# A change to a kernel

A Trainium2 kernel in raw Bass. Each change is traced through the code before it is run; then its result is given, and at the end why.

## The inputs

From the reference program:

~~~python
kernel_name = 'mk_dlrm_tower_d1_rec_r8_4e80d6'
~~~

The reference program's inputs, by name, type and shape:

~~~text
dense_ctx: float32 [512, 16]
ids: int32 [512, 39]
tbl_0: float32 [1000, 16]
tbl_1: float32 [125000, 16]
tbl_2: float32 [125000, 16]
tbl_3: float32 [1250, 16]
tbl_4: float32 [12500, 16]
tbl_5: float32 [12500, 16]
tbl_6: float32 [12500, 16]
tbl_7: float32 [1000, 16]
tbl_8: float32 [12500, 16]
tbl_9: float32 [1000, 16]
tbl_10: float32 [1000, 16]
tbl_11: float32 [12500, 16]
tbl_12: float32 [125000, 16]
tbl_13: float32 [1000, 16]
tbl_14: float32 [12500, 16]
tbl_15: float32 [1250, 16]
tbl_16: float32 [125000, 16]
tbl_17: float32 [1250, 16]
tbl_18: float32 [1000, 16]
tbl_19: float32 [1000, 16]
tbl_20: float32 [12500, 16]
tbl_21: float32 [1000, 16]
tbl_22: float32 [1250, 16]
tbl_23: float32 [1250, 16]
tbl_24: float32 [125000, 16]
tbl_25: float32 [1250, 16]
tbl_26: float32 [1000, 16]
tbl_27: float32 [12500, 16]
tbl_28: float32 [1250, 16]
tbl_29: float32 [1000, 16]
tbl_30: float32 [12500, 16]
tbl_31: float32 [1000, 16]
tbl_32: float32 [1250, 16]
tbl_33: float32 [12500, 16]
tbl_34: float32 [125000, 16]
tbl_35: float32 [125000, 16]
tbl_36: float32 [1250, 16]
tbl_37: float32 [1000, 16]
tbl_38: float32 [1250, 16]
W_top1: float32 [400, 512]
b_top1: float32 [512]
W_top2: float32 [512, 256]
b_top2: float32 [256]
W_top3: float32 [256, 1]
L0_rec_f0: float32 [1521, 128]
L0_rec_f1: float32 [4992, 128]
L0_rec_f2: float32 [4992, 128]
~~~

## The kernel

This version passes the check below.

~~~python
from contextlib import ExitStack
import concourse.bass as bass
from concourse import mybir
F32 = mybir.dt.float32
F32R = mybir.dt.float32r
I32 = mybir.dt.int32
ALU = mybir.AluOpType
ACT = mybir.ActivationFunctionType
AX = mybir.AxisListType
B, F, D = 512, 39, 16
M = 128
BB = 32
NBLK = B // BB
COLS = BB * D
TILES = 4
TB = BB // TILES
SHIFTS = (F + 1) // 2
SPT = 3
L0T = -(-SHIFTS // SPT)
ROWS = SPT * F
FPC = 4
CH = -(-F // FPC)
GF = 4
NG = -(-F // GF)
FX = F + 1
PATTERN = ["adaadadaad", "adaadadaad", "adaadadaad", "adaadadaad"]
DIRECT = 2
D_RING, A_RING, P_RING = 2, 3, 4
D_OFF = [sum(p.count("d") for p in PATTERN[:t]) for t in range(TILES + 1)]
A_OFF = [sum(p.count("a") for p in PATTERN[:t]) for t in range(TILES + 1)]
ND, NA = D_OFF[TILES], A_OFF[TILES]
assert ND % D_RING == 0 and NA % A_RING == 0
P_OFF = [A_OFF[t] - DIRECT * t for t in range(TILES + 1)]
NP = P_OFF[TILES]
assert NP % P_RING == 0
ADD_OFF = [P_OFF[t] - t for t in range(TILES + 1)]
NADD = ADD_OFF[TILES]
Z0_AT = {(0, 0): [2], (0, 2): [3], (0, 3): [4], (1, 1): [5], (1, 2): [6]}
L0_AT = {(0, 6): 0, (0, 8): 1, (1, 1): 2, (1, 4): 3, (1, 7): 4, (2, 0): 6, (2, 3): 5}
Z0_AT_FIRST = {(0, 2): [0], (0, 3): [1, 2], (1, 1): [3, 4], (1, 2): [5], (1, 3): [6]}
L0_AT_FIRST = {(1, 2): 0, (1, 4): 1, (1, 6): 2, (1, 9): 3, (2, 1): 4, (2, 2): 6, (2, 4): 5}
WARMING = 3
SPLIT = [2, 3, 4, 5]
ON_POOL = SPLIT[0]
L0_END = 5
NS = len(SPLIT)
ZL_POOL_AT = (0, 1)
ZL_POOL_AT_FIRST = (1, 0)
ZH_AT = {(0, 3): 2, (0, 5): 3, (1, 0): 4, (1, 2): 5}
ZL_AT = {(0, 3): 3, (1, 0): 4, (1, 3): 5}
ZH_AT_FIRST = {(1, 1): 2, (1, 3): 3, (1, 4): 4, (1, 5): 5}
ZL_AT_FIRST = {(1, 2): 3, (1, 3): 4, (2, 0): 5}
assert all(sorted(at.values()) == SPLIT for at in (ZH_AT, ZH_AT_FIRST))
CUR0_AT, SUM_AT = (2, 3), (2, 3)
HIGH_AT = {(2, 4): 0, (3, 0): 1, (3, 2): 2}
SCALARS_AT = {(2, 5): 0, (3, 1): 1, (3, 3): 2}
LOW_AT = {(2, 3): 0, (3, 1): 1, (3, 2): 2}
EARLY_Z0_AT = {(3, 2): 0, (3, 3): 1}
FIRST_PIECES = [(0, 1), (1, 3), (3, 5), (5, L0T)]
GATHERS_AT = [0, 4, 3, 3]
GATHERS_AT_FIRST = [0, 0, 5, 5]
LAST = BB * (F - FPC * (CH - 1))
assert BB * FPC == 128 and SHIFTS % FPC == 0
SCR_DMAS, LOAD_DMAS = 3, 4
W2_EARLY = 28
W2_CHUNK, W2_RING = 7, 3
W2_CHUNKS = [(f, min(f + W2_CHUNK, F)) for f in range(0, F, W2_CHUNK)]
W2_AHEAD = 3
L2_RING = 4
assert W2_EARLY % W2_CHUNK == 0 and W2_RING * W2_CHUNK * M + L2_RING * B <= F * M
def on_pool(f):
    return f % 4 == 3
def turn(f, pool):
    return sum(on_pool(i) == pool for i in range(f + 1))
def adds_before_free(p):
    t = max(t for t in range(TILES) if P_OFF[t] <= p)
    return ADD_OFF[t] + max(p - P_OFF[t], 1)
def starts(b):
    return isinstance(b, int) and b == 0
def build(nc, tables, ids, w0a, w0b, w1, w2, wt1, bt1, wt2, bt2, wt3, dense, mask, ident, out):
    scratch = nc.dram_tensor("x0_rows", (F + SHIFTS, BB, D), F32, kind="Internal").ap()
    scr_rows = scratch.rearrange("f b d -> f (b d)")
    H1T, H2T = wt1.shape[1] // 128, wt2.shape[1] // 128
    with ExitStack() as ctx:
        def sb(name, shape, dt=F32):
            return ctx.enter_context(nc.sbuf_tensor(name, shape, dt))
        def sem(name):
            return ctx.enter_context(nc.semaphore(name))
        w1h = sb("w1h", [128, F * M], F32R)
        w1l = sb("w1l", [128, F * M], F32R)
        w0s = sb("w0s", [128, L0T, M])
        wt1_sb = sb("wt1_sb", [128, 4, H1T * 128])
        w0h = sb("w0h", [128, NS * M], F32R)
        w0l = sb("w0l", [128, NS * M], F32R)
        wt3_sb = sb("wt3_sb", [128, H2T])
        bt1_sb = sb("bt1_sb", [128, H1T])
        bt2_sb = sb("bt2_sb", [128, H2T])
        mask_sb = sb("mask_sb", [128, TB])
        ident_sb = sb("ident_sb", [128, ROWS])
        ids_sb = sb("ids_sb", [128, (NBLK + 1) * CH], I32)
        base_sb = ids_sb[:, NBLK * CH:(NBLK + 1) * CH]
        idx = sb("idx", [128, CH], I32)
        idx_first = sb("idx_first", [128, 2, CH], I32)
        emb = sb("emb", [128, CH, D])
        emb_first = sb("emb_first", [128, 2, CH, D])
        x0t = sb("x0t", [128, COLS])
        pairs = sb("pairs", [128, L0T, COLS])
        z0h = sb("z0h", [128, NS * COLS], F32R)
        z0l = sb("z0l", [128, NS * COLS], F32R)
        x1f = sb("x1f", [128, COLS])
        x1h = sb("x1h", [128, COLS], F32R)
        x1l = sb("x1l", [128, COLS], F32R)
        x0c = sb("x0c", [128, TILES, FX])
        prods = sb("prods", [128, P_RING, GF * M])
        parts = sb("parts", [128, 2, 2 + DIRECT, GF * M])
        cur1 = sb("cur1", [128, 2, M])
        x0d = sb("x0d", [128, 2, TB, FX])
        gram = sb("gram", [128, FX, B])
        s0 = sb("s0", [128, B])
        graw = gram[:, :, :].rearrange("p f b -> p (f b)")
        w1raw = graw[:, 0:F * M]
        w0braw = graw[:, F * M:F * M + L0T * M].rearrange("p (t m) -> p t m", m=M)
        w2early = pairs[:, :, :].rearrange("p t n -> p (t n)")
        w2late = prods[:, :, :].rearrange("p k n -> p (k n)")[:, 0:(F - W2_EARLY) * M]
        h1 = prods[:, 0:H1T, :]
        h2 = parts[:, 0, 0:H2T, :]
        wt2_sb = parts[:, 1, 0:H1T * H2T * 128 // B, :].rearrange("p a n -> p (a n)").rearrange("p (k n) -> p k n", k=H1T)
        dense_sb = x0t[0:16, :]
        s2 = x1f
        y_sb = s0[0:1, :]
        def w2_slot(w, i):
            at = M * W2_CHUNK * (i % W2_RING)
            return w[:, at:at + M * (W2_CHUNKS[i][1] - W2_CHUNKS[i][0])]
        def gram_slot(w, f):
            at = M * W2_CHUNK * W2_RING + B * (f % L2_RING)
            return w[:, at:at + B]
        def w2_part(a, b):
            if b <= W2_EARLY:
                return w2early[:, M * a:M * b]
            return w2late[:, M * (a - W2_EARLY):M * (b - W2_EARLY)]
        psd = [ctx.enter_context(nc.psum_tensor(f"psd{i}", [128, 512], F32)) for i in range(D_RING)]
        psa = [ctx.enter_context(nc.psum_tensor(f"psa{i}", [128, 512], F32)) for i in range(A_RING)]
        ps0 = ctx.enter_context(nc.psum_tensor("ps0", [128, 512], F32))
        pst = ctx.enter_context(nc.psum_tensor("pst", [128, 512], F32))
        psg = ctx.enter_context(nc.psum_tensor("psg", [128, 512], F32))
        ids_in, w0_in, w1_in, const_in, mlp_in, wt2_in, w2a_in, w2b_in = (
            sem(n) for n in ("ids_in", "w0_in", "w1_in", "const_in", "mlp_in", "wt2_in", "w2a_in", "w2b_in"))
        w0_summed = sem("w0_summed")
        w1h_ready = sem("w1h_ready")
        w1l_ready = sem("w1l_ready")
        ones_ready = sem("ones_ready")
        idx_ready = sem("idx_ready")
        gathered_first = [sem(f"gathered_first{i}") for i in range(2)]
        gathered = sem("gathered")
        scr_written = sem("scr_written")
        loaded = sem("loaded")
        loaded_first = [sem(f"loaded_first{i}") for i in range(len(FIRST_PIECES) - 1)]
        z0_ready = sem("z0_ready")
        w0h_ready = sem("w0h_ready")
        w0l_ready = sem("w0l_ready")
        z0h_ready = sem("z0h_ready")
        z0l_ready = sem("z0l_ready")
        z0l_pool = sem("z0l_pool")
        l0_done = sem("l0_done")
        tr_done = sem("tr_done")
        x1f_ready = sem("x1f_ready")
        x1h_ready = sem("x1h_ready")
        x1l_ready = sem("x1l_ready")
        x0c_ready = sem("x0c_ready")
        y_d = sem("y_d")
        y_a = sem("y_a")
        acc_steps = sem("acc_steps")
        act_prods = sem("act_prods")
        pool_adds = sem("pool_adds")
        c1_ready = sem("c1_ready")
        x0d_ready = sem("x0d_ready")
        g2_done = sem("g2_done")
        g2_copied = sem("g2_copied")
        w2h_ready = sem("w2h_ready")
        w2l_pool = sem("w2l_pool")
        w2l_dve = sem("w2l_dve")
        gh_ready = sem("gh_ready")
        gl_pool = sem("gl_pool")
        gl_dve = sem("gl_dve")
        l2_steps = sem("l2_steps")
        s2_ready = sem("s2_ready")
        h1_done = sem("h1_done")
        h1_ready = sem("h1_ready")
        h2_done = sem("h2_done")
        h2_ready = sem("h2_ready")
        y_done = sem("y_done")
        y_ready = sem("y_ready")
        stored = sem("stored")
        block = ctx.enter_context(nc.Block())
        @block.sync
        def _(sp):
            def rows_at(row, parts, n):
                return bass.AP(scr_rows.tensor, row * COLS, [[D, parts], [FPC * COLS, n], [1, D]])
            def rows_to_dram(b):
                src = emb
                if starts(b):
                    src = emb_first[:, 0, :, :]
                    sp.wait_ge(gathered_first[0], 16 * CH)
                elif isinstance(b, int) and b == 1:
                    src = emb_first[:, 1, :, :]
                    sp.wait_ge(gathered_first[1], 16 * CH)
                    sp.wait_ge(loaded, 16 * LOAD_DMAS)
                    for done in loaded_first:
                        sp.wait_ge(done, 16 * SPT)
                else:
                    sp.wait_ge(gathered, 16 * CH * (b - 1))
                    sp.wait_ge(loaded, 16 * LOAD_DMAS * b)
                sp.dma_start(rows_at(0, 128, CH - 1), src[:, 0:CH - 1, :]).then_inc(scr_written, 16)
                sp.dma_start(rows_at(FPC * (CH - 1), LAST, 1), src[0:LAST, CH - 1:CH, :]).then_inc(scr_written, 16)
                sp.dma_start(rows_at(F, 128, SHIFTS // FPC), src[:, 0:SHIFTS // FPC, :]).then_inc(scr_written, 16)
            def load_rows(b):
                sp.wait_ge(scr_written, 16 * SCR_DMAS * (b + 1))
                sp.wait_ge(l0_done, b)
                sp.wait_ge(tr_done, b)
                src = bass.AP(scr_rows.tensor, 0, [[0, SPT], [COLS, F], [1, COLS]])
                sp.dma_start(x0t[0:ROWS, :], src).then_inc(loaded, 16)
                for k in range(SPT):
                    n = len(range(k, SHIFTS, SPT))
                    src = bass.AP(scr_rows.tensor, k * COLS, [[COLS, F], [SPT * COLS, n], [1, COLS]])
                    sp.dma_start(pairs[F * k:F * k + F, 0:n, :], src).then_inc(loaded, 16)
            def load_first_rows():
                sp.wait_ge(scr_written, 16 * SCR_DMAS)
                src = bass.AP(scr_rows.tensor, 0, [[0, SPT], [COLS, F], [1, COLS]])
                sp.dma_start(x0t[0:ROWS, :], src).then_inc(loaded, 16)
                for (first, end), done in zip(FIRST_PIECES, [loaded, *loaded_first]):
                    for k in range(SPT):
                        n = min(end, len(range(k, SHIFTS, SPT))) - first
                        src = bass.AP(scr_rows.tensor, (k + SPT * first) * COLS, [[COLS, F], [SPT * COLS, n], [1, COLS]])
                        sp.dma_start(pairs[F * k:F * k + F, first:first + n, :], src).then_inc(done, 16)
            sp.dma_start(ids_sb[:, :], ids).then_inc(ids_in, 16)
            sp.dma_start(w0s[0:ROWS, :, :], w0a).then_inc(w0_in, 16)
            sp.dma_start(w0braw[F:ROWS, 0, :], w0b[F:ROWS, 0, :]).then_inc(w0_in, 16)
            sp.dma_start(w0braw[0:ROWS, 1:L0T, :], w0b[:, 1:L0T, :]).then_inc(w0_in, 16)
            sp.dma_start(w1raw.rearrange("g (f m) -> g f m", m=M), w1.rearrange("(f g) m -> g f m", g=128)).then_inc(w1_in, 16)
            rows_to_dram(0)
            load_first_rows()
            rows_to_dram(1)
            load_rows(1)
            rows_to_dram(2)
            load_rows(2)
            with sp.Fori(1, NBLK - 2) as b:
                rows_to_dram(b + 2)
                load_rows(b + 2)
            w2v = w2.rearrange("(f g) m -> g f m", g=128)
            sp.dma_start(wt1_sb[:, 0:3, :], wt1[0:384, :].rearrange("(k p) n -> p k n", p=128)).then_inc(mlp_in, 16)
            sp.dma_start(wt1_sb[0:16, 3, :], wt1[384:400, :]).then_inc(mlp_in, 16)
            sp.wait_ge(l0_done, NBLK)
            sp.dma_start(w2early.rearrange("g (f m) -> g f m", m=M), w2v[:, 0:W2_EARLY, :]).then_inc(w2a_in, 16)
            sp.wait_ge(tr_done, NBLK)
            sp.dma_start(dense_sb, dense).then_inc(mlp_in, 16)
            sp.wait_ge(pool_adds, NBLK * NADD)
            sp.dma_start(w2late.rearrange("g (f m) -> g f m", m=M), w2v[:, W2_EARLY:F, :]).then_inc(w2b_in, 16)
            sp.wait_ge(c1_ready, NBLK * TILES)
            sp.dma_start(wt2_sb, wt2.rearrange("(k p) n -> p k n", p=128)).then_inc(wt2_in, 16)
            sp.wait_ge(y_ready, 1)
            sp.dma_start(out.rearrange("b o -> o b"), y_sb[:, :]).then_inc(stored, 16)
            sp.wait_ge(stored, 16)
        @block.gpsimd
        def _(pool):
            def row_numbers(b, at):
                pool.wait_ge(scr_written, 16 * SCR_DMAS * b)
                pool.tensor_tensor(idx[:, :], ids_sb[:, at], base_sb, ALU.add).then_inc(idx_ready, 1)
            def gather(c):
                n = BB * min(FPC, F - FPC * c)
                pool.indirect_dma_start(emb[0:n, c, :], None, tables,
                                        bass.IndirectOffsetOnAxis(idx[0:n, c:c + 1], 0)).then_inc(gathered, 16)
            def block_of(b, ahead, gather_ahead, at=None):
                c = 0
                gathers = GATHERS_AT_FIRST if starts(b) else GATHERS_AT
                first_tile = min(t for t in range(TILES) if gathers[t])
                for t in range(TILES):
                    T = b * TILES + t
                    n_adds = ADD_OFF[t + 1] - ADD_OFF[t]
                    for k in range(max(n_adds, gathers[t])):
                        if gather_ahead and t == first_tile - 1 and k == n_adds - 1:
                            row_numbers(b + 3, at)
                        if k == 1:
                            pool.wait_ge(x0c_ready, T + 1)
                            if t >= 2 or not starts(b):
                                pool.wait_ge(g2_done, T - 1)
                            pool.tensor_tensor(x0d[:, t % 2, :, :],
                                               x0c[:, t, :].unsqueeze(1).to_broadcast([128, TB, FX]),
                                               mask_sb[:, :].unsqueeze(2).to_broadcast([128, TB, FX]),
                                               ALU.mult).then_inc(x0d_ready, 1)
                        if k < n_adds:
                            p = P_OFF[t] + k + 1
                            if k == 0:
                                if t >= 2 or not starts(b):
                                    pool.wait_ge(c1_ready, T - 1)
                            else:
                                pool.wait_ge(pool_adds, b * NADD + ADD_OFF[t] + k)
                            pool.wait_ge(act_prods, b * NA + A_OFF[t] + k + 2)
                            first = prods[:, (p - 1) % P_RING, :] if k == 0 else parts[:, t % 2, 1, :]
                            if gather_ahead and t == first_tile and k == 0:
                                pool.wait_ge(idx_ready, b + 4)
                            pool.tensor_tensor(parts[:, t % 2, 1, :], first, prods[:, p % P_RING, :],
                                               ALU.add).then_inc(pool_adds, 1)
                        if ahead and (t, k) == (ZL_POOL_AT_FIRST if starts(b) else ZL_POOL_AT):
                            pool.wait_ge(z0h_ready, b * NS + 1)
                            pool.tensor_tensor(z0l[0:ROWS, 0:COLS], pairs[0:ROWS, ON_POOL, :],
                                               z0h[0:ROWS, 0:COLS].bitcast(F32), ALU.subtract).then_inc(z0l_pool, 1)
                        if gather_ahead and k < gathers[t]:
                            gather(c)
                            c += 1
            pool.wait_ge(ids_in, 16)
            for b in range(2):
                pool.tensor_tensor(idx_first[:, b, :], ids_sb[:, b * CH:b * CH + CH], base_sb, ALU.add).then_inc(idx_ready, 1)
                pool.wait_ge(idx_ready, b + 1)
                for c in range(CH):
                    n = BB * min(FPC, F - FPC * c)
                    pool.indirect_dma_start(emb_first[0:n, b, c, :], None, tables,
                                            bass.IndirectOffsetOnAxis(idx_first[0:n, b, c:c + 1], 0)
                                            ).then_inc(gathered_first[b], 16)
            pool.tensor_tensor(idx[:, :], ids_sb[:, 2 * CH:3 * CH], base_sb, ALU.add).then_inc(idx_ready, 1)
            pool.memset(x0c[:, :, F:FX], 1.0).then_inc(ones_ready, 1)
            pool.wait_ge(idx_ready, 3)
            for c in range(CH):
                gather(c)
            pool.wait_ge(ones_ready, 1)
            pool.wait_ge(const_in, 16 * 5)
            block_of(0, True, True, slice(3 * CH, 4 * CH))
            with pool.Fori(1, NBLK - 3) as b:
                block_of(b, True, True, bass.ds((b + 3) * CH, CH))
            block_of(NBLK - 3, True, False)
            block_of(NBLK - 2, True, False)
            block_of(NBLK - 1, False, False)
            pool.wait_ge(w2h_ready, 1)
            pool.tensor_tensor(w2_slot(w1l, 0), w2_part(*W2_CHUNKS[0]), w2_slot(w1h, 0).bitcast(F32),
                               ALU.subtract).then_inc(w2l_pool, 1)
            for f in range(F):
                if on_pool(f):
                    pool.wait_ge(gh_ready, f + 1)
                    if f >= L2_RING:
                        pool.wait_ge(l2_steps, f - L2_RING + 1)
                    pool.tensor_tensor(gram_slot(w1l, f), gram[:, f, :], gram_slot(w1h, f).bitcast(F32),
                                       ALU.subtract).then_inc(gl_pool, 1)
        @block.vector
        def _(dve):
            def z0(b, k):
                if k == 0:
                    dve.wait_ge(loaded, 16 * LOAD_DMAS * (b + 1))
                if starts(b):
                    for (first, end), done in zip(FIRST_PIECES[1:], loaded_first):
                        if k == first:
                            dve.wait_ge(done, 16 * SPT)
                rows = F * len(range(SPT * k, min(SPT * k + SPT, SHIFTS)))
                dve.tensor_tensor(pairs[0:rows, k, :], x0t[0:rows, :], pairs[0:rows, k, :], ALU.mult).then_inc(z0_ready, 1)
            def pair_low_part(b, k):
                i = SPLIT.index(k)
                dve.wait_ge(z0h_ready, (b - 1) * NS + i + 1)
                c = slice(COLS * i, COLS * i + COLS)
                dve.tensor_tensor(z0l[0:ROWS, c], pairs[0:ROWS, k, :], z0h[0:ROWS, c].bitcast(F32),
                                  ALU.subtract).then_inc(z0l_ready, 1)
            def low_part(b, t):
                dve.wait_ge(x1h_ready, b * TILES + t + 1)
                c = slice(128 * t, 128 * t + 128)
                dve.tensor_tensor(x1l[:, c], x1f[:, c], x1h[:, c].bitcast(F32), ALU.subtract).then_inc(x1l_ready, 1)
            def sum_cur0(b, at):
                dve.wait_ge(x1f_ready, b + 1)
                dve.tensor_reduce(s0[:, at], x1f[:, :].rearrange("p (b d) -> p b d", d=D), AX.X, ALU.add)
            def finish_tile(T, t):
                if not isinstance(T, int) or T >= 2:
                    dve.wait_ge(g2_done, T - 1)
                dve.tensor_reduce(cur1[:, t % 2, :],
                                  parts[:, t % 2, :, :].rearrange("p k (j m) -> p m (k j)", m=M),
                                  AX.X, ALU.add).then_inc(c1_ready, 1)
            def block_of(b, ahead, ahead2, at=None):
                for t in range(TILES):
                    T = b * TILES + t
                    groups = [g for g in range(NG) if PATTERN[t][g] == "d"]
                    for n, g in enumerate(groups):
                        d = D_OFF[t] + n
                        y = psd[d % D_RING]
                        G = b * ND + d
                        dve.wait_ge(y_d, G + 1)
                        if n == 0:
                            dve.wait_ge(x0c_ready, T + 1)
                            dve.tensor_tensor(parts[:, t % 2, 0, :].rearrange("p (j m) -> p j m", m=M),
                                              y[:, :].rearrange("p (j m) -> p j m", m=M),
                                              x0c[:, t, GF * g:GF * g + GF].unsqueeze(2).to_broadcast([128, GF, M]),
                                              ALU.mult).then_inc(acc_steps, 2)
                        else:
                            nf = min(GF, F - GF * g)
                            for j in range(nf):
                                if j == 0:
                                    dve.wait_ge(acc_steps, 2 * G - 1)
                                if j == 2:
                                    dve.wait_ge(acc_steps, 2 * G)
                                acc = parts[:, t % 2, 0, M * j:M * j + M]
                                op = dve.scalar_tensor_tensor(acc, y[:, M * j:M * j + M],
                                                              x0c[:, t, GF * g + j:GF * g + j + 1], acc,
                                                              ALU.mult, ALU.add)
                                if j in (1, nf - 1):
                                    op.then_inc(acc_steps, 1)
                        if n == 0:
                            tp = (t - 1) % TILES
                            bp = b if t else b - 1
                            if t or not starts(b):
                                dve.wait_ge(act_prods, bp * NA + A_OFF[tp + 1])
                                dve.wait_ge(pool_adds, bp * NADD + ADD_OFF[tp + 1])
                                dve.wait_ge(acc_steps, 2 * (bp * ND + D_OFF[tp + 1]))
                                finish_tile(T - 1, tp)
                        if t == 1 and n == 3:
                            low_part(b, TILES - 1)
                        z0_at = Z0_AT_FIRST if starts(b) else Z0_AT
                        if ahead:
                            for k in z0_at.get((t, n), []):
                                z0(b + 1, k)
                            zl_at = ZL_AT_FIRST if starts(b) else ZL_AT
                            if (t, n) in zl_at:
                                pair_low_part(b + 1, zl_at[t, n])
                        if ahead and (t, n) == SUM_AT:
                            sum_cur0(b + 1, at)
                        if ahead and (t, n) in LOW_AT:
                            low_part(b + 1, LOW_AT[t, n])
                        if ahead2 and (t, n) in EARLY_Z0_AT:
                            z0(b + 2, EARLY_Z0_AT[t, n])
            dve.memset(w0braw[0:F, 0, :], 0.0).then_inc(w0_summed, 1)
            dve.wait_ge(w0_summed, 1)
            dve.wait_ge(w0_in, 48)
            dve.tensor_tensor(w0s[0:ROWS, :, :], w0s[0:ROWS, :, :], w0braw[0:ROWS, :, :], ALU.add).then_inc(w0_summed, 1)
            split_w0 = w0s[0:ROWS, SPLIT[0]:SPLIT[-1] + 1, :].rearrange("p t m -> p (t m)")
            dve.wait_ge(w0h_ready, 1)
            dve.tensor_tensor(w0l[0:ROWS, :], split_w0, w0h[0:ROWS, :].bitcast(F32), ALU.subtract).then_inc(w0l_ready, 1)
            third = F * M // 3
            for k in range(3):
                c = slice(k * third, (k + 1) * third)
                dve.wait_ge(w1h_ready, k + 1)
                dve.tensor_tensor(w1l[:, c], w1raw[:, c], w1h[:, c].bitcast(F32), ALU.subtract).then_inc(w1l_ready, 1)
            for k in range(L0T):
                z0(0, k)
            for t in range(3):
                low_part(0, t)
            sum_cur0(0, slice(0, BB))
            block_of(0, True, True, slice(BB, 2 * BB))
            with dve.Fori(1, NBLK - 2) as b:
                block_of(b, True, True, bass.ds((b + 1) * BB, BB))
            block_of(NBLK - 2, True, False, slice((NBLK - 1) * BB, NBLK * BB))
            block_of(NBLK - 1, False, False)
            dve.wait_ge(act_prods, NBLK * NA)
            dve.wait_ge(pool_adds, NBLK * NADD)
            dve.wait_ge(acc_steps, 2 * NBLK * ND)
            finish_tile(NBLK * TILES - 1, TILES - 1)
            for f in range(F):
                for i in range(1, len(W2_CHUNKS)):
                    if f == (W2_CHUNKS[i - 1][0] - W2_AHEAD if i > 1 else 0):
                        dve.wait_ge(w2h_ready, i + 1)
                        if i >= W2_RING:
                            dve.wait_ge(l2_steps, W2_CHUNKS[i - W2_RING][1])
                        dve.tensor_tensor(w2_slot(w1l, i), w2_part(*W2_CHUNKS[i]), w2_slot(w1h, i).bitcast(F32),
                                          ALU.subtract).then_inc(w2l_dve, 1)
                if not on_pool(f):
                    dve.wait_ge(gh_ready, f + 1)
                    if f >= L2_RING:
                        dve.wait_ge(l2_steps, f - L2_RING + 1)
                    dve.tensor_tensor(gram_slot(w1l, f), gram[:, f, :], gram_slot(w1h, f).bitcast(F32),
                                      ALU.subtract).then_inc(gl_dve, 1)
        @block.scalar
        def _(act):
            def load_cur0(b):
                act.wait_ge(l0_done, b + 1)
                if not starts(b):
                    act.wait_ge(x1l_ready, b * TILES)
                act.activation(x1f[:, :], ps0[:, :], ACT.Copy).then_inc(x1f_ready, 1)
                act.wait_ge(x1f_ready, b + 1)
            def pair_high_part(b, k):
                i = SPLIT.index(k)
                act.wait_ge(z0_ready, b * L0T + k + 1)
                act.wait_ge(l0_done, b)
                c = slice(COLS * i, COLS * i + COLS)
                act.activation(z0h[0:ROWS, c], pairs[0:ROWS, k, :], ACT.Copy).then_inc(z0h_ready, 1)
            def high_part(b, t):
                c = slice(128 * t, 128 * t + 128)
                if not starts(b):
                    act.wait_ge(y_d, (b - 1) * ND + D_OFF[t + 1])
                act.activation(x1h[:, c], x1f[:, c], ACT.Copy).then_inc(x1h_ready, 1)
            def scalars(b, t):
                act.wait_ge(tr_done, b + 1)
                if not starts(b):
                    act.wait_ge(acc_steps, 2 * ((b - 1) * ND + D_OFF[t + 1]))
                    act.wait_ge(x0d_ready, (b - 1) * TILES + t + 1)
                act.activation(x0c[:, t, 0:F], pst[:, ROWS * t:ROWS * t + F], ACT.Copy).then_inc(x0c_ready, 1)
            def gram_out(T, at):
                act.wait_ge(g2_done, T + 1)
                act.activation(gram[:, :, at], psg[:, 0:TB * FX].rearrange("p (b f) -> p f b", f=FX),
                               ACT.Copy).then_inc(g2_copied, 1)
            def block_of(b, ahead):
                for t in range(TILES):
                    T = b * TILES + t
                    groups = [g for g in range(NG) if PATTERN[t][g] == "a"]
                    for n, g in enumerate(groups):
                        a = A_OFF[t] + n
                        y = psa[a % A_RING]
                        act.wait_ge(y_a, b * NA + a + 1)
                        if n == 0:
                            act.wait_ge(x0c_ready, T + 1)
                        if n < len(groups) - DIRECT:
                            p = P_OFF[t] + n
                            dst = prods[:, p % P_RING, :]
                            if p >= P_RING:
                                act.wait_ge(pool_adds, b * NADD + adds_before_free(p - P_RING))
                            elif not starts(b):
                                act.wait_ge(pool_adds, (b - 1) * NADD + adds_before_free(p - P_RING + NP))
                        else:
                            dst = parts[:, t % 2, 2 + n - (len(groups) - DIRECT), :]
                            if t >= 2 or not starts(b):
                                act.wait_ge(c1_ready, T - 1)
                        for j in range(GF):
                            op = act.activation(dst[:, M * j:M * j + M], y[:, M * j:M * j + M], ACT.Copy,
                                                scale=x0c[:, t, GF * g + j:GF * g + j + 1])
                        op.then_inc(act_prods, 1)
                        if n == 1 and (t >= 2 or not starts(b)):
                            at = (slice((T - 2) * TB, (T - 1) * TB) if isinstance(T, int)
                                  else bass.ds((T - 2) * TB, TB))
                            gram_out(T - 2, at)
                        zh_at = ZH_AT_FIRST if starts(b) else ZH_AT
                        if ahead and (t, n) in zh_at:
                            pair_high_part(b + 1, zh_at[t, n])
                        if t == 0 and n == 0:
                            high_part(b, 3)
                        if t == 0 and n == 2:
                            scalars(b, 3)
                        if ahead:
                            if (t, n) == CUR0_AT:
                                load_cur0(b + 1)
                            if (t, n) in HIGH_AT:
                                high_part(b + 1, HIGH_AT[t, n])
                            if (t, n) in SCALARS_AT:
                                scalars(b + 1, SCALARS_AT[t, n])
            act.dma_start(ident_sb[0:ROWS, :], ident).then_inc(const_in, 16)
            act.dma_start(mask_sb[:, :], mask).then_inc(const_in, 16)
            act.dma_start(bt1_sb[:, :], bt1).then_inc(const_in, 16)
            act.dma_start(bt2_sb[:, :], bt2).then_inc(const_in, 16)
            act.dma_start(wt3_sb[:, :], wt3).then_inc(const_in, 16)
            split_w0 = w0s[0:ROWS, SPLIT[0]:SPLIT[-1] + 1, :].rearrange("p t m -> p (t m)")
            act.wait_ge(w0_summed, 2)
            act.activation(w0h[0:ROWS, :], split_w0, ACT.Copy).then_inc(w0h_ready, 1)
            act.wait_ge(w1_in, 16)
            third = F * M // 3
            for k in range(3):
                c = slice(k * third, (k + 1) * third)
                act.activation(w1h[:, c], w1raw[:, c], ACT.Copy).then_inc(w1h_ready, 1)
            load_cur0(0)
            for t in range(3):
                high_part(0, t)
            act.wait_ge(w1l_ready, 3)
            for t in range(3):
                scalars(0, t)
            block_of(0, True)
            with act.Fori(1, NBLK - 2) as b:
                block_of(b, True)
            block_of(NBLK - 2, True)
            block_of(NBLK - 1, False)
            def w2_high(i):
                if i >= W2_RING:
                    act.wait_ge(l2_steps, W2_CHUNKS[i - W2_RING][1])
                if W2_CHUNKS[i][0] == W2_EARLY:
                    act.wait_ge(w2b_in, 16)
                act.activation(w2_slot(w1h, i), w2_part(*W2_CHUNKS[i]), ACT.Copy).then_inc(w2h_ready, 1)
            act.wait_ge(y_a, NBLK * NA)
            act.wait_ge(y_d, NBLK * ND)
            act.wait_ge(w2a_in, 16)
            w2_high(0)
            for T in range(NBLK * TILES - 2, NBLK * TILES):
                gram_out(T, slice(T * TB, (T + 1) * TB))
                if T == NBLK * TILES - 2:
                    w2_high(1)
            act.wait_ge(g2_copied, NBLK * TILES)
            for f in range(F):
                for i in range(2, len(W2_CHUNKS)):
                    if f == W2_CHUNKS[i - 1][0] - W2_AHEAD:
                        w2_high(i)
                if f >= L2_RING:
                    act.wait_ge(l2_steps, f - L2_RING + 1)
                act.activation(gram_slot(w1h, f), gram[:, f, :], ACT.Copy).then_inc(gh_ready, 1)
            act.wait_ge(l2_steps, F)
            act.activation(s2[:, :], psg[:, :], ACT.Copy).then_inc(s2_ready, 1)
            act.wait_ge(const_in, 16 * 5)
            act.wait_ge(pool_adds, NBLK * NADD)
            for m, y in enumerate([ps0, pst, psa[0], psa[1]][:H1T]):
                act.wait_ge(h1_done, m + 1)
                act.activation(h1[:, m, :], y[:, :], ACT.Relu, bias=bt1_sb[:, m:m + 1]).then_inc(h1_ready, 1)
            for m in range(H2T):
                act.wait_ge(h2_done, m + 1)
                act.activation(h2[:, m, :], psd[m][:, :], ACT.Relu, bias=bt2_sb[:, m:m + 1]).then_inc(h2_ready, 1)
            act.wait_ge(y_done, 1)
            act.activation(y_sb[:, :], psg[0:1, :], ACT.Copy).then_inc(y_ready, 1)
        @block.tensor
        def _(pe):
            def layer0(b, k):
                if k == 0 and not starts(b):
                    pe.wait_ge(x1f_ready, b)
                pe.wait_ge(z0_ready, b * L0T + k + 1)
                if k in SPLIT and not starts(b):
                    i = SPLIT.index(k)
                    pe.wait_ge(z0h_ready, (b - 1) * NS + i + 1)
                    if k == ON_POOL:
                        pe.wait_ge(z0l_pool, b)
                    else:
                        pe.wait_ge(z0l_ready, (b - 1) * (NS - 1) + i)
                    c = slice(COLS * i, COLS * i + COLS)
                    w = slice(M * i, M * i + M)
                    pe.matmul(ps0[:, :], w0h[0:ROWS, w], z0h[0:ROWS, c], start=False, stop=False)
                    pe.matmul(ps0[:, :], w0h[0:ROWS, w], z0l[0:ROWS, c], start=False, stop=False)
                    op = pe.matmul(ps0[:, :], w0l[0:ROWS, w], z0h[0:ROWS, c], start=False, stop=(k == L0_END))
                    if k == L0_END:
                        op.then_inc(l0_done, 1)
                    return
                rows = F * len(range(SPT * k, min(SPT * k + SPT, SHIFTS)))
                op = pe.matmul(ps0[:, :], w0s[0:rows, k, :], pairs[0:rows, k, :], start=(k == 0), stop=(k == L0_END))
                if k == L0_END:
                    op.then_inc(l0_done, 1)
            def turn_x0(b):
                pe.wait_ge(loaded, 16 * LOAD_DMAS * (b + 1))
                if not starts(b):
                    pe.wait_ge(x0c_ready, b * TILES)
                for t in range(TILES):
                    op = pe.transpose(pst[:, ROWS * t:ROWS * t + ROWS], x0t[0:ROWS, 128 * t:128 * t + 128], ident_sb[0:ROWS, :])
                op.then_inc(tr_done, 1)
            def grams(T, t):
                pe.wait_ge(c1_ready, T + 1)
                pe.wait_ge(x0d_ready, T + 1)
                if not isinstance(T, int) or T > 0:
                    pe.wait_ge(g2_copied, T)
                pe.matmul(psg[:, 0:TB * FX], cur1[:, t % 2, :], x0d[:, t % 2, :, :].rearrange("p b f -> p (b f)"),
                          start=True, stop=True).then_inc(g2_done, 1)
            def block_of(b, ahead):
                for t in range(TILES):
                    T = b * TILES + t
                    d, a = D_OFF[t], A_OFF[t]
                    hi, lo = x1h[:, 128 * t:128 * t + 128], x1l[:, 128 * t:128 * t + 128]
                    pe.wait_ge(x1h_ready, T + 1)
                    for g in range(NG):
                        n = M * min(GF, F - GF * g)
                        c = slice(GF * M * g, GF * M * g + n)
                        if PATTERN[t][g] == "d":
                            y, full = psd[d % D_RING], y_d
                            if d >= D_RING or not starts(b):
                                pe.wait_ge(acc_steps, 2 * (b * ND + d - D_RING + 1))
                            d += 1
                        else:
                            y, full = psa[a % A_RING], y_a
                            if a >= A_RING or not starts(b):
                                pe.wait_ge(act_prods, b * NA + a - A_RING + 1)
                            a += 1
                        pe.matmul(y[:, 0:n], hi, w1h[:, c], start=True, stop=False)
                        pe.matmul(y[:, 0:n], hi, w1l[:, c], start=False, stop=False)
                        if g == 0:
                            pe.wait_ge(x1l_ready, T + 1)
                        pe.matmul(y[:, 0:n], lo, w1h[:, c], start=False, stop=True).then_inc(full, 1)
                        if ahead:
                            l0_at = L0_AT_FIRST if starts(b) else L0_AT
                            if (t, g) in l0_at:
                                layer0(b + 1, l0_at[t, g])
                            if t == 1 and g == 5:
                                turn_x0(b + 1)
                        if g == NG - 1 and (t or not starts(b)):
                            grams(T - 1, (t - 1) % TILES)
            pe.wait_ge(w0_summed, 2)
            pe.wait_ge(scr_written, 16 * SCR_DMAS)
            for _ in range(WARMING):
                pe.matmul(ps0[:, :], w0s[0:ROWS, 0, :], w0s[0:ROWS, 0:4, :].rearrange("p t m -> p (t m)"), start=True, stop=True)
            pe.wait_ge(const_in, 16 * 5)
            turn_x0(0)
            for k in [*(k for k in range(L0T) if k != L0_END), L0_END]:
                layer0(0, k)
            pe.wait_ge(w1h_ready, 3)
            pe.wait_ge(w1l_ready, 3)
            pe.wait_ge(w0l_ready, 1)
            block_of(0, True)
            with pe.Fori(1, NBLK - 2) as b:
                block_of(b, True)
            block_of(NBLK - 2, True)
            block_of(NBLK - 1, False)
            pe.wait_ge(mlp_in, 16 * 3)
            pe.wait_ge(x1f_ready, NBLK)
            pe.wait_ge(x0c_ready, NBLK * TILES)
            banks = [ps0, pst, psa[0], psa[1]][:H1T]
            for m, y in enumerate(banks):
                c = slice(128 * m, 128 * m + 128)
                if m == 2:
                    grams(NBLK * TILES - 1, TILES - 1)
                    pe.wait_ge(act_prods, NBLK * NA)
                pe.matmul(y[:, :], wt1_sb[:, 0, c], s0[:, :], start=True, stop=False)
                pe.matmul(y[:, :], wt1_sb[0:16, 3, c], dense_sb, start=False, stop=False)
            pe.wait_ge(g2_copied, NBLK * TILES)
            for f in range(F):
                i = f // W2_CHUNK
                if f == W2_CHUNKS[i][0]:
                    pe.wait_ge(w2h_ready, i + 1)
                    if i == 0:
                        pe.wait_ge(w2l_pool, 1)
                    else:
                        pe.wait_ge(w2l_dve, i)
                m = slice(M * (f % W2_CHUNK), M * (f % W2_CHUNK) + M)
                w_high, w_low = w2_slot(w1h, i)[:, m], w2_slot(w1l, i)[:, m]
                pe.wait_ge(gh_ready, f + 1)
                pe.matmul(psg[:, :], w_high, gram_slot(w1h, f), start=(f == 0), stop=False)
                pe.matmul(psg[:, :], w_low, gram_slot(w1h, f), start=False, stop=False)
                if on_pool(f):
                    pe.wait_ge(gl_pool, turn(f, True))
                else:
                    pe.wait_ge(gl_dve, turn(f, False))
                op = pe.matmul(psg[:, :], w_high, gram_slot(w1l, f), start=False, stop=(f == F - 1))
                op.then_inc(l2_steps, 1)
            for m, y in enumerate(banks):
                c = slice(128 * m, 128 * m + 128)
                pe.matmul(y[:, :], wt1_sb[:, 1, c], gram[:, F, :], start=False, stop=False)
            pe.wait_ge(s2_ready, 1)
            for m, y in enumerate(banks):
                c = slice(128 * m, 128 * m + 128)
                pe.matmul(y[:, :], wt1_sb[:, 2, c], s2[:, :], start=False, stop=True).then_inc(h1_done, 1)
            pe.wait_ge(wt2_in, 16)
            for k in range(H1T):
                pe.wait_ge(h1_ready, k + 1)
                for m in range(H2T):
                    op = pe.matmul(psd[m][:, :], wt2_sb[:, k, 128 * m:128 * m + 128], h1[:, k, :],
                                   start=(k == 0), stop=(k == H1T - 1))
                    if k == H1T - 1:
                        op.then_inc(h2_done, 1)
            for k in range(H2T):
                pe.wait_ge(h2_ready, k + 1)
                op = pe.matmul(psg[0:1, :], wt3_sb[:, k:k + 1], h2[:, k, :], start=(k == 0), stop=(k == H2T - 1))
            op.then_inc(y_done, 1)
def kernel(**inputs):
    import numpy as np
    import concourse.bacc as bacc
    from concourse.bass_utils import run_bass_kernel_spmd
    nc = bacc.Bacc("TRN2", target_bir_lowering=False, num_devices=1)
    arr = {k: np.asarray(v) for k, v in inputs.items()}
    tabs = [arr[f"tbl_{f}"] for f in range(F)]
    start = np.concatenate([[0], np.cumsum([t.shape[0] for t in tabs])])[:F]
    ids = np.concatenate([arr["ids"], arr["ids"][:, 0:CH * FPC - F]], axis=1)
    ids = ids.reshape(NBLK, BB, CH, FPC).transpose(3, 1, 0, 2).reshape(128, NBLK * CH)
    first_row = np.zeros(CH * FPC, np.int32)
    first_row[:F] = start
    base = np.repeat(first_row.reshape(CH, FPC).T, BB, axis=0)
    f_of = np.arange(SPT * L0T * F).reshape(SPT * L0T, F) % F
    g_of = (f_of + np.arange(SPT * L0T)[:, None]) % F
    w0 = arr["L0_rec_f0"]
    def by_tile(rows):
        return np.ascontiguousarray(w0[rows.reshape(-1)].reshape(L0T, ROWS, M).transpose(1, 0, 2))
    samples = np.arange(128)[:, None] // D == np.arange(TB)[None, :]
    arrays = {
        "tables": np.concatenate(tabs, axis=0),
        "ids_and_first_rows": np.ascontiguousarray(np.concatenate([ids, base], axis=1).astype(np.int32)),
        "w0_pairs": by_tile(f_of * F + g_of),
        "w0_mirrored": by_tile(g_of * F + f_of),
        "w1": arr["L0_rec_f1"],
        "w2": arr["L0_rec_f2"],
        "w_top1": arr["W_top1"],
        "b_top1": np.ascontiguousarray(arr["b_top1"].reshape(-1, 128).T),
        "w_top2": arr["W_top2"],
        "b_top2": np.ascontiguousarray(arr["b_top2"].reshape(-1, 128).T),
        "w_top3": np.ascontiguousarray(arr["W_top3"].reshape(-1, 128).T),
        "dense": np.ascontiguousarray(arr["dense_ctx"].T),
        "sample_mask": samples.astype(np.float32),
        "identity": np.eye(ROWS, dtype=np.float32),
    }
    args = [nc.dram_tensor(k, v.shape, mybir.dt.from_np(v.dtype), kind="ExternalInput").ap() for k, v in arrays.items()]
    out = nc.dram_tensor("out_0", (B, 1), F32, kind="ExternalOutput").ap()
    build(nc, *args, out)
    result = run_bass_kernel_spmd(nc, [arrays], core_ids=[0])
    return result.results[0]["out_0"]
~~~

## The check

Each version is built for the chip and then run in the instruction-level simulator with its race detector on. The run must end, and the outputs must be finite and agree with the reference within bounds. A version can fail by a data race, a semaphore race, a deadlock, NaN or inf, wrong values, a read of memory that it has not written, or a refusal by the build. The simulator fills memory that was never written with NaN and refuses most reads of bytes that still belong to an earlier tile. The race detector takes semaphore waits and drains, with what follows from them, as order. Queue order serves between TensorE's matmuls and transposes, except in the row-tile case below; on another engine it does not order a compute instruction's write after an earlier compute instruction's read, whatever the distance. It also counts as data races, when nothing orders them, two engines on one PSUM bank and 32-partition quadrant, reads included; two matmuls from different row tiles of one tiling mode into one bank and quadrant; and two Pool instructions in which different Q7 cores both read or both write the same 16 partitions, the cores being counted from each operand's start partition. A wait on an engine's compute instruction covers its earlier compute instructions. Most reads of SBUF or PSUM bytes last written under another tensor's name are refused, padding included.

## Change 1, to the kernel above

~~~diff
--- before.py
+++ after.py
@@ -51,7 +51,7 @@
 ZH_AT_FIRST = {(1, 1): 2, (1, 3): 3, (1, 4): 4, (1, 5): 5}
 ZL_AT_FIRST = {(1, 2): 3, (1, 3): 4, (2, 0): 5}
 assert all(sorted(at.values()) == SPLIT for at in (ZH_AT, ZH_AT_FIRST))
-CUR0_AT, SUM_AT = (2, 3), (2, 3)
+SUM_AT = (2, 3)
 HIGH_AT = {(2, 4): 0, (3, 0): 1, (3, 2): 2}
 SCALARS_AT = {(2, 5): 0, (3, 1): 1, (3, 3): 2}
 LOW_AT = {(2, 3): 0, (3, 1): 1, (3, 2): 2}
@@ -107,7 +107,6 @@
         pairs = sb("pairs", [128, L0T, COLS])
         z0h = sb("z0h", [128, NS * COLS], F32R)
         z0l = sb("z0l", [128, NS * COLS], F32R)
-        x1f = sb("x1f", [128, COLS])
         x1h = sb("x1h", [128, COLS], F32R)
         x1l = sb("x1l", [128, COLS], F32R)
         x0c = sb("x0c", [128, TILES, FX])
@@ -126,7 +125,7 @@
         h2 = parts[:, 0, 0:H2T, :]
         wt2_sb = parts[:, 1, 0:H1T * H2T * 128 // B, :].rearrange("p a n -> p (a n)").rearrange("p (k n) -> p k n", k=H1T)
         dense_sb = x0t[0:16, :]
-        s2 = x1f
+        s2 = parts[:, 0, 2, :]
         y_sb = s0[0:1, :]
         def w2_slot(w, i):
             at = M * W2_CHUNK * (i % W2_RING)
@@ -163,7 +162,7 @@
         z0l_pool = sem("z0l_pool")
         l0_done = sem("l0_done")
         tr_done = sem("tr_done")
-        x1f_ready = sem("x1f_ready")
+        s0_summed = sem("s0_summed")
         x1h_ready = sem("x1h_ready")
         x1l_ready = sem("x1l_ready")
         x0c_ready = sem("x0c_ready")
@@ -359,10 +358,11 @@
             def low_part(b, t):
                 dve.wait_ge(x1h_ready, b * TILES + t + 1)
                 c = slice(128 * t, 128 * t + 128)
-                dve.tensor_tensor(x1l[:, c], x1f[:, c], x1h[:, c].bitcast(F32), ALU.subtract).then_inc(x1l_ready, 1)
+                dve.tensor_tensor(x1l[:, c], ps0[:, c], x1h[:, c].bitcast(F32), ALU.subtract).then_inc(x1l_ready, 1)
             def sum_cur0(b, at):
-                dve.wait_ge(x1f_ready, b + 1)
-                dve.tensor_reduce(s0[:, at], x1f[:, :].rearrange("p (b d) -> p b d", d=D), AX.X, ALU.add)
+                dve.wait_ge(l0_done, b + 1)
+                dve.tensor_reduce(s0[:, at], ps0[:, :].rearrange("p (b d) -> p b d", d=D), AX.X,
+                                  ALU.add).then_inc(s0_summed, 1)
             def finish_tile(T, t):
                 if not isinstance(T, int) or T >= 2:
                     dve.wait_ge(g2_done, T - 1)
@@ -405,7 +405,7 @@
                                 dve.wait_ge(pool_adds, bp * NADD + ADD_OFF[tp + 1])
                                 dve.wait_ge(acc_steps, 2 * (bp * ND + D_OFF[tp + 1]))
                                 finish_tile(T - 1, tp)
-                        if t == 1 and n == 3:
+                        if t == 0 and n == 0:
                             low_part(b, TILES - 1)
                         z0_at = Z0_AT_FIRST if starts(b) else Z0_AT
                         if ahead:
@@ -434,9 +434,9 @@
                 dve.tensor_tensor(w1l[:, c], w1raw[:, c], w1h[:, c].bitcast(F32), ALU.subtract).then_inc(w1l_ready, 1)
             for k in range(L0T):
                 z0(0, k)
+            sum_cur0(0, slice(0, BB))
             for t in range(3):
                 low_part(0, t)
-            sum_cur0(0, slice(0, BB))
             block_of(0, True, True, slice(BB, 2 * BB))
             with dve.Fori(1, NBLK - 2) as b:
                 block_of(b, True, True, bass.ds((b + 1) * BB, BB))
@@ -462,12 +462,6 @@
                                       ALU.subtract).then_inc(gl_dve, 1)
         @block.scalar
         def _(act):
-            def load_cur0(b):
-                act.wait_ge(l0_done, b + 1)
-                if not starts(b):
-                    act.wait_ge(x1l_ready, b * TILES)
-                act.activation(x1f[:, :], ps0[:, :], ACT.Copy).then_inc(x1f_ready, 1)
-                act.wait_ge(x1f_ready, b + 1)
             def pair_high_part(b, k):
                 i = SPLIT.index(k)
                 act.wait_ge(z0_ready, b * L0T + k + 1)
@@ -476,9 +470,13 @@
                 act.activation(z0h[0:ROWS, c], pairs[0:ROWS, k, :], ACT.Copy).then_inc(z0h_ready, 1)
             def high_part(b, t):
                 c = slice(128 * t, 128 * t + 128)
+                if t == 0:
+                    act.wait_ge(s0_summed, b + 1)
+                else:
+                    act.wait_ge(x1l_ready, b * TILES + t)
                 if not starts(b):
                     act.wait_ge(y_d, (b - 1) * ND + D_OFF[t + 1])
-                act.activation(x1h[:, c], x1f[:, c], ACT.Copy).then_inc(x1h_ready, 1)
+                act.activation(x1h[:, c], ps0[:, c], ACT.Copy).then_inc(x1h_ready, 1)
             def scalars(b, t):
                 act.wait_ge(tr_done, b + 1)
                 if not starts(b):
@@ -526,8 +524,6 @@
                         if t == 0 and n == 2:
                             scalars(b, 3)
                         if ahead:
-                            if (t, n) == CUR0_AT:
-                                load_cur0(b + 1)
                             if (t, n) in HIGH_AT:
                                 high_part(b + 1, HIGH_AT[t, n])
                             if (t, n) in SCALARS_AT:
@@ -545,7 +541,6 @@
             for k in range(3):
                 c = slice(k * third, (k + 1) * third)
                 act.activation(w1h[:, c], w1raw[:, c], ACT.Copy).then_inc(w1h_ready, 1)
-            load_cur0(0)
             for t in range(3):
                 high_part(0, t)
             act.wait_ge(w1l_ready, 3)
@@ -594,7 +589,7 @@
         def _(pe):
             def layer0(b, k):
                 if k == 0 and not starts(b):
-                    pe.wait_ge(x1f_ready, b)
+                    pe.wait_ge(x1l_ready, b * TILES)
                 pe.wait_ge(z0_ready, b * L0T + k + 1)
                 if k in SPLIT and not starts(b):
                     i = SPLIT.index(k)
@@ -678,7 +673,7 @@
             block_of(NBLK - 2, True)
             block_of(NBLK - 1, False)
             pe.wait_ge(mlp_in, 16 * 3)
-            pe.wait_ge(x1f_ready, NBLK)
+            pe.wait_ge(x1l_ready, NBLK * TILES)
             pe.wait_ge(x0c_ready, NBLK * TILES)
             banks = [ps0, pst, psa[0], psa[1]][:H1T]
             for m, y in enumerate(banks):
~~~

### Trace

1. The hunks, in order.
- `CUR0_AT` goes; `SUM_AT = (2, 3)` stays.
- SBUF tensor `x1f` [128, 512] goes.
- `s2` becomes `parts[:, 0, 2, :]`.
- Semaphore `x1f_ready` is replaced by `s0_summed`.
- `low_part` reads `ps0[:, c]` instead of `x1f`. `sum_cur0` waits on `l0_done`, reads `ps0` and increments `s0_summed`.
- `low_part(b, 3)` moves from (1, 3) to (0, 0).
- At start `sum_cur0(0)` comes before the three `low_part(0, t)`.
- `load_cur0` goes, with its waits on `l0_done`, `x1l_ready` and `x1f_ready`, and both its calls.
- `high_part` waits on `s0_summed` for t = 0 or `x1l_ready` for t > 0, and reads `ps0`.
- PE `layer0` k = 0 and the tail wait on `x1l_ready`.

2. Operands. `low_part` has one PSUM input (`ps0`) and one SBUF input (`x1h`), output in SBUF. The Trainium skill's PSUM page allows VectorE at most one PSUM tensor input, so this is legal. The reduce and the ScalarE Copy each have one PSUM input. Both engines may read PSUM, and all starts are 4-byte aligned. `parts[:, 0, 2, :]` has GF * M = 512 columns, so `s2[:, :]` keeps shape [128, 512]. SBUF use falls.

3. Bank `ps0`: can ScalarE and VectorE touch it together? The Trainium skill's PSUM page makes two engines on one bank and quadrant a collision, reads included. The chain for block B:
- PE ends `layer0(B, 5)`, `l0_done` = B+1.
- DVE `sum_cur0` waits `l0_done >= B+1`, then `s0_summed` = B+1.
- ACT `high_part(B, 0)` waits `s0_summed >= B+1`, then `x1h_ready` = 4B+1.
- DVE `low_part(B, 0)` waits 4B+1, then `x1l_ready` = 4B+1.
- ACT `high_part(B, 1)` waits `x1l_ready >= 4B+1`, and so on.
- `high_part(B, 3)` waits 4B+3, and `low_part(B, 3)` waits `x1h_ready >= 4B+4`.
- PE `layer0(B+1, 0)` waits `x1l_ready >= 4(B+1)`.
Every handover has a semaphore on the finishing instruction. For B = 0 the start has `sum_cur0(0)` before the low parts, and `high_part(0, 0)` waits `s0_summed >= 1`. For B = 15 the tail waits `x1l_ready >= 64` before the first `wt1` matmul overwrites `ps0`. The bank is never shared.

4. Is `stop` at k = 5 really the last write? `L0_AT` puts k = 6 at (2, 0) and k = 5 at (2, 3); the first block has (2, 2) and (2, 4). k = 5 is last, k = 0 first. The warming matmuls precede both on PE and lead into the same `l0_done`.

5. Does ACT at (2, 4) deadlock with DVE at (2, 3)? "adaadadaad" has d at g = 1, 4, 6, 9 and a at g = 0, 2, 3, 5, 7, 8. ACT (2, 4) is after g = 7; DVE (2, 3) is after g = 9. So ACT waits for a sum that needs PE to pass g = 8 and g = 9.
- PE g = 8 is a group n = 5, with `act_prods` needed up to n = 2. ACT has issued n = 4 and its increment comes before `high_part`. Passes.
- PE g = 9 needs `acc_steps` of the d group two back (g = 4). DVE does that without ACT.
- PE `layer0` k = 5 comes at g = 3 or 4, earlier, and its split parts were issued by ACT at (1, 2) or (1, 5), and by DVE at (1, 3) or (2, 0).
- DVE (2, 0) `finish_tile` needs the `act_prods` and `pool_adds` of tile 1, both before ACT (2, 4).
The sum therefore runs and ACT proceeds. DVE then stands in `low_part(b+1, 0)` at (2, 3), needing only that ACT instruction, whose other wait is `y_d >= b*ND + D_OFF[1]`, long met.

6. Tile 3. ACT (3, 0) `high_part(b+1, 1)` waits for DVE's low 0, issued at (2, 3). DVE (3, 0) `finish_tile` wants all tile-2 `act_prods`; ACT finishes n = 5 after leaving (2, 4), before (3, 0). DVE (3, 1) low 1 waits for ACT (3, 0). ACT (3, 2), after g = 3, waits for low 1 at DVE (3, 1), after g = 4. Does PE reach g = 4? g = 3 (n = 2) needs only the previous tile's `act_prods`, and g = 4 needs only DVE's earlier d groups. Yes. DVE (3, 2) low 2 waits for ACT (3, 2), which then proceeds. `gram_out` at (3, 1) needs tile 1's gram, issued at PE's tile-2 end after `c1_ready` from DVE (2, 0). No cycle.

7. The next block's (0, 0). ACT `high_part(b, 3)` waits `x1l_ready >= 4b+3`, from DVE (3, 2) before or the start, and `y_d >= b*ND`, from PE's previous tile 3. DVE (0, 0), after g = 1 and `finish_tile`, issues low 3 and waits for `x1h_ready = 4b+4`. ACT's n = 0 copy needs `pool_adds` only to the first add of the preceding tile 3, which needs `c1_ready` through tile 1. PE wants `x1l_ready >= 4(b+1)` at (0, 6), or (1, 2) in block 0: later than g = 1. The old place, (1, 3), would have been too late; the move settles it. Block 0: `x0c_ready >= 1` comes from `scalars(0, 0)`, whose `tr_done` does not depend on this. Block 15 with `ahead` False still issues both halves of tile 3. Closed.

8. WAR on `x1h` now that `load_cur0` and its `x1l_ready` wait are gone. `high_part(b+1, 0)` overwrites columns DVE read in `low_part(b, 0)`. `s0_summed >= b+2` comes from a DVE instruction after `low_part(b, 3)`, and a wait covers that engine's earlier ones. Tiles 1 to 3 follow on later `x1l_ready` counts. Against PE reads, `y_d >= b*ND + D_OFF[t+1]` stays, and g = 9 is the tile's last group.

9. WAR on `x1l`, PE against `low_part(b+1, t)`: DVE waits on `x1h_ready`, whose ACT instruction waited on that same `y_d`. For t = 3, earlier than before, ACT's wait is `y_d >= b*ND`, all of the previous block. It holds.

10. `s0` and the tail. PE reads `s0` after `x1l_ready >= 64`; `low_part(15, 3)` follows `sum_cur0(15)` on DVE, so the sum is covered. Its columns are disjoint per block.

11. `s2` in `parts[:, 0, 2]`. The last use is tile 2 of block 15: ACT writes, DVE's `finish_tile` reads. ACT writes `s2` after `l2_steps >= 39`, and PE waited on `gl_dve`, which DVE increments after all its `finish_tile` work. `wt2_sb` is in half 1, so disjoint. `h2` takes slots 0 to H2T-1, and `psd[m]` limits H2T to 2, so slot 2 is free of it. In any case `h2_done` follows the `s2` matmuls on PE. PE waits `s2_ready >= 1`, and the bytes are written under the name `parts`. Closed.

12. Values. `x1f` was an fp32 copy of `ps0`; reading `ps0` gives the same numbers to the split, the low part and the sum. `ps0` holds them until step 3's last wait. The removed self-wait on `x1f_ready` guarded a read that no longer exists. Each semaphore here has one incrementing engine.

13. Weighing. Nothing found fails. The riskiest access is `low_part(b, 3)` reading `ps0` while PE nears the next layer 0; `pe.wait_ge(x1l_ready, b * TILES)` closes it. Next is ACT at (2, 4) waiting for DVE after g = 9, closed by the three-deep `psa` ring. The forecast is a pass.

Verdict before the run: it passes the check (chance of passing: 93 in 100).

### Result

The version passed the check. It also gave the right result on a Trainium2 chip.

## Why change 1 passed

A near version deadlocked:

~~~text
DeadlockException: Deadlock detected!
simulate(): machine quiescent with 7 timeline(s) still parked — deadlock:
  Core 0: PE waits for DVE, DVE waits for PE.
  The program has branches, so an instruction said to be still to come may never run.
  Core 0: PE is stuck at I-2600 (EventSemaphore, just before kernel.py:610): x1l_ready (Sem131) is 3 and must be >= 4. DVE I-754 (TensorTensor, kernel.py:361) would add 1, but comes 18 instructions after I-729, where DVE is stuck; 12 more instructions would add to it.
[cut]
~~~

From that version to this one:

~~~diff
--- before.py
+++ after.py
@@ -406,5 +406,5 @@
                                 dve.wait_ge(acc_steps, 2 * (bp * ND + D_OFF[tp + 1]))
                                 finish_tile(T - 1, tp)
-                        if t == 1 and n == 3:
+                        if t == 0 and n == 0:
                             low_part(b, TILES - 1)
                         z0_at = Z0_AT_FIRST if starts(b) else Z0_AT
~~~

The weak point is when DVE releases `ps0`. PE now starts the next layer 0 only after `pe.wait_ge(x1l_ready, b * TILES)`, so all four low parts of the current block must be finished. `L0_AT_FIRST` puts that wait in block 0 after tile 1's g = 2, with value 4. Later blocks have it at (0, 6).

With `low_part(b, TILES - 1)` under `if t == 1 and n == 3`, DVE issues it only after tile 1's fourth d group, g = 9. PE is parked after g = 2, so it cannot issue even g = 4, which is DVE's n = 1 in that tile. The message fits: `x1l_ready` is 3 and must be at least 4, and the `TensorTensor` that would add 1 comes 18 instructions after the one where DVE is stuck. It does not print DVE's own wait; likely that is `dve.wait_ge(y_d, G + 1)` for g = 4.

Under `if t == 0 and n == 0` the low part follows tile 0's g = 1, before both placements of the PE wait. ACT supplies its `x1h` at (0, 0). The deciding rule comes from the code: an engine's queue issues in order, so each increment must be reachable without passing the wait that needs it. The message confirms it.

The trace in hindsight. The forecast was right. 

Step 7 decided it. It placed the new wait at (0, 6), or (1, 2) in block 0, and said the old place (1, 3) came too late, which the near version's run confirms. Recounted, ACT's first copy of a block needs 9 + 1 = 10 adds of the previous block, the first add of tile 3, as stated.

Step 3's semaphore chain keeps ScalarE and VectorE apart on `ps0`. The pass and the right result on the chip agree with it, though the chip run alone would not exclude a rare collision. The pass also settles steps 5 and 6 on the waits in tiles 2 and 3, and step 11 on `s2` in `parts`.

To carry over. When a change removes a copy and makes the next PSUM write wait for the last reader instead, check in the first block and a later one that this reader's issue place needs no matmul queued behind that wait.
